# A change to a kernel

A Trainium2 kernel in Tile for eight cores. Each change is traced through the code before it is run; then its result is given, and at the end why.

## The inputs

From the reference program:

~~~python
kernel_name = 'mk_vit_tower_d1_tok_img1024_r4_1e1252'
~~~

The reference program's inputs, by name, type and shape, before any split over the cores:

~~~text
x: bfloat16 [8, 3, 256, 256]
L0_tok_scharr: bfloat16 [2, 1, 3, 3]
L0_attn_norm1_w: bfloat16 [256]
L0_attn_norm1_b: bfloat16 [256]
L0_attn_norm2_w: bfloat16 [256]
L0_attn_norm2_b: bfloat16 [256]
L0_attn_wq: bfloat16 [256, 256]
L0_attn_wk: bfloat16 [256, 256]
L0_attn_wv: bfloat16 [256, 256]
L0_attn_wo: bfloat16 [256, 256]
L0_attn_w1: bfloat16 [1024, 256]
L0_attn_b1: bfloat16 [1024]
L0_attn_w2: bfloat16 [256, 1024]
L0_attn_b2: bfloat16 [256]
L0_attn_ls1: bfloat16 [256]
L0_attn_ls2: bfloat16 [256]
L0_ffn_gate_w: bfloat16 [16, 256]
L0_ffn_w1: bfloat16 [16, 128, 256]
L0_ffn_w3: bfloat16 [16, 128, 256]
L0_ffn_w2: bfloat16 [16, 256, 128]
L0_ffn_sw1: bfloat16 [128, 256]
L0_ffn_sw3: bfloat16 [128, 256]
L0_ffn_sw2: bfloat16 [256, 128]
~~~

## The kernel

This version passes the check below.

~~~python
import numpy as np
from concourse import bass, mybir
F32 = mybir.dt.float32
F32R = mybir.dt.float32r
BF16 = mybir.dt.bfloat16
ALU = mybir.AluOpType
ACTF = mybir.ActivationFunctionType
AX = mybir.AxisListType
NEG = -1.0e30
EPS = 1e-5
GRAY = (0.2989, 0.587, 0.114)
def input_shard_spec():
    e8 = ("core_a", "core_b", "hbm")
    return {
        "x": (e8, None, None, None),
        "L0_attn_w1": (e8, None),
        "L0_attn_w2": (None, e8),
        "L0_ffn_w1": (e8, None, None),
        "L0_ffn_w3": (e8, None, None),
        "L0_ffn_w2": (e8, None, None),
    }
def _bf16(a):
    import ml_dtypes
    return np.ascontiguousarray(a).astype(ml_dtypes.bfloat16)
def _consts():
    p = np.arange(128)
    dst = p[:, None] - p[None, :]
    c = np.where((dst >= 0) & (dst < 125), 0.0, NEG)
    w = np.where(p[None, :] >= p[:, None] + 4, 0.0, NEG)
    inv = 1.0 / 10000.0 ** (np.arange(0, 16, 2, dtype=np.float32) / 16)
    fr = np.arange(256, dtype=np.float32)[:, None] * inv[None, :]
    emb = np.concatenate([fr, fr], axis=1)
    cos, sin = np.cos(emb), np.sin(emb)
    sgn = np.concatenate([-np.ones(8), np.ones(8)])
    cosT = np.tile(cos.T, (8, 1))
    sinT = np.tile((sin * sgn[None, :]).T, (8, 1))
    late = np.concatenate([w, c, w.T, c.T, cosT, sinT], axis=1)
    f = np.zeros((128, 26), np.float32)
    f[:, 0] = (p // 16) % 2 == 0
    f[:, 1] = (p // 16) % 2 == 1
    f[:, 2] = p % 32 == 16
    f[:, 3] = p % 32 == 0
    f[:, 4] = -0.5
    for dj in range(3):
        for ch in range(3):
            f[dj * 3 + ch, 8 + dj:26:3] = 0.5 * GRAY[ch]
            f[dj * 3 + ch, 6] = dj != 0
            f[dj * 3 + ch, 7] = dj != 2
    sel = np.kron(np.eye(8), np.ones((1, 128)))
    gs = []
    for g in GRAY:
        hi = float(_bf16(np.float32([g]))[0])
        gs += [hi, float(_bf16(np.float32([np.float32(g) - np.float32(hi)]))[0])]
    return _bf16(late), f, _bf16(sel), gs
class _InOrder:
    def __init__(self, tc, eng):
        self._tc, self._eng = tc, eng
    def __getattr__(self, name):
        f = getattr(self._eng, name)
        def call(*a, **k):
            r = f(*a, **k)
            return self._tc.keep_in_program_order(r)
        return call
def kernel(tc, ins, outs):
    nc = tc.nc
    ins = {k: v[tuple(slice(None) for _ in v.shape)] for k, v in ins.items()}
    out = outs[0][:, :, :]
    V, S, G, T = (_InOrder(tc, e) for e in (nc.vector, nc.scalar, nc.gpsimd, nc.tensor))
    GF = nc.gpsimd
    cl, cf, csel, gs = _consts()
    d_cl = nc.inline_tensor(cl, name="const_late")
    d_cf = nc.inline_tensor(cf, name="const_f")
    d_sel = nc.inline_tensor(csel, name="const_sel")
    x = ins["x"]
    grp = [list(range(8))]
    with (
        tc.sbuf_pool(name="sb", bufs=1) as sb,
        tc.sbuf_pool(name="rot", bufs=4) as rot,
        tc.psum_pool(name="ps", bufs=8) as psp,
        tc.tile_pool(name="dr", bufs=1, space=bass.MemoryType.DRAM) as drp,
    ):
        def st(name, shape, dt=BF16):
            return sb.tile(shape, dt, name=name)
        def bank(dt=F32):
            return psp.tile([128, 512 if dt in (F32, F32R) else 1024], dt, name="b", tag="b")
        xs = st("xs", [128, 3, 2, 256])
        xv = x.rearrange("b c (i p) w -> (b c) p i w", p=128)
        sch = ins["L0_tok_scharr"]
        scb = st("scb", [128, 18])
        xh = st("xh", [9, 2, 256])
        cF = st("cF", [128, 26], F32)
        cG = st("cG", [128, 6, 128])
        SP = _InOrder(tc, nc.sync)
        S.dma_start(out=scb[:], in_=bass.AP(sch.tensor, sch.offset, [[0, 128], [1, 18]]))
        S.preload_act_table(ACTF.Exp)
        SP.dma_start(out=xs[:, 0], in_=xv[0])
        SP.dma_start(out=xs[:, 1], in_=xv[1])
        SP.dma_start(out=xs[:, 2], in_=xv[2])
        SP.dma_start(out=cF[:], in_=d_cf[:, :])
        SP.dma_start(out=xh[:].rearrange("p r w -> p (r w)"),
                     in_=bass.AP(x.tensor, x.offset + 127 * 256 - 1, [[1, 3], [65536, 3], [1, 512]]))
        wq = st("wqn", [128, 4, 2, 256])
        def load_w(n):
            SP.dma_start(out=wq[:, n], in_=ins["L0_attn_" + ("wq", "wk", "wv", "wo")[n]].rearrange("(a p) d -> p a d", p=128))
        load_w(0)
        load_w(1)
        vec = st("vec", [8, 128])
        vec2 = st("vec2", [4, 128])
        vrow = {}
        def load_v(names):
            for n in names:
                r = len(vrow)
                vrow[n] = 2 * r
                t = vec[2 * r:2 * r + 2] if r < 4 else vec2[2 * r - 8:2 * r - 6]
                SP.dma_start(out=t, in_=ins["L0_attn_" + n].rearrange("(a p) -> a p", p=128))
        load_v(("norm1_w", "norm1_b", "ls1", "ls2"))
        load_w(2)
        sw = st("sw", [128, 3, 256])
        SP.dma_start(out=sw[:, 0], in_=ins["L0_ffn_sw1"][:, :])
        SP.dma_start(out=sw[:, 1], in_=ins["L0_ffn_sw3"][:, :])
        SP.dma_start(out=sw[:, 2].rearrange("p (a h) -> p a h", a=2),
                     in_=ins["L0_ffn_sw2"].rearrange("(a p) h -> p a h", p=128))
        gw = st("gw", [16, 256])
        SP.dma_start(out=gw[:], in_=ins["L0_ffn_gate_w"][:, :])
        mw = st("mw", [128, 2, 3, 256])
        SP.dma_start(out=mw[:, :, 0], in_=ins["L0_ffn_w1"].rearrange("e h d -> h e d"))
        SP.dma_start(out=mw[:, :, 1], in_=ins["L0_ffn_w3"].rearrange("e h d -> h e d"))
        for e in range(2):
            SP.dma_start(out=mw[:, e, 2].rearrange("p (a h) -> p a h", a=2),
                         in_=ins["L0_ffn_w2"][e].rearrange("(a p) h -> p a h", p=128))
        cL = st("cL", [128, 512 + 512])
        SP.dma_start(out=cL[:], in_=d_cl[:, :])
        fw1 = st("fw1", [128, 256])
        SP.dma_start(out=fw1[:], in_=ins["L0_attn_w1"][:, :])
        fw2 = st("fw2", [128, 2, 128])
        SP.dma_start(out=fw2[:], in_=ins["L0_attn_w2"].rearrange("(a p) f -> p a f", p=128))
        load_w(3)
        load_v(("norm2_w", "norm2_b"))
        zz = st("zz", [128, 256])
        sm4 = st("sm4", [128, 4, 128])
        gr = st("gr", [128, 2, 258], F32R)
        hb = st("hb", [9, 2, 2, 128], F32R)
        Mz = st("Mz", [128, 2, 2, 288])
        va = st("va", [128, 2, 16, 17])
        ones = st("ones", [1, 128])
        V.memset(zz[:], 0.0)
        V.memset(sm4[:], 0.0)
        V.memset(gr[:, :, 0:1].bitcast(F32), 0.0)
        V.memset(gr[:, :, 257:258].bitcast(F32), 0.0)
        V.memset(hb[:].bitcast(F32), 0.0)
        V.memset(va[:, :, :, 16:17], 1.0)
        V.memset(ones[:], 1.0)
        for k, off, val in ((0, 0, 1.0), (1, 1, 0.5), (2, 0, 0.5), (3, -1, 0.5)):
            G.affine_select(sm4[:, k], sm4[:, k], [[1, 128]], ALU.not_equal, val, base=-off, channel_multiplier=-1)
        ident = sm4[:, 0]
        b1r = st("b1r", [128, 128])
        brow = st("brow", [1, 2, 256])
        sel = st("sel", [128, 1024])
        xhm = st("xhm", [9, 2, 256], F32R)
        scf = st("scf", [128, 18], F32)
        for n in range(6):
            V.tensor_scalar(cG[:, n], ident, gs[n], None, ALU.mult)
        V.tensor_copy(scf[:], scb[:])
        bm = st("bm", [128, 6, 128], F32R)
        def spin(n):
            w_ = bank()
            for _ in range(n):
                T.matmul(w_[:, 0:256], zz[:, 0:128], zz[:], start=True, stop=True)
        def spinb(n, w_):
            for _ in range(n):
                T.matmul(w_[:, 0:256], zz[:, 0:128], zz[:], start=True, stop=True)
        spin(12)
        pgr = [bank(), bank()]
        for n in range(6):
            for i in range(2):
                T.matmul(pgr[i][:, 0:256], cG[:, n], xs[:, n // 2, i], start=n == 0, stop=n == 5)
        tmps = [st("bt%d" % q, [128, 128]) for q in range(6)]
        sc = lambda q, di: scf[:, (q // 3) * 9 + di * 3 + q % 3:(q // 3) * 9 + di * 3 + q % 3 + 1]
        for q in range(6):
            S.activation(tmps[q][:], sm4[:, 1], ACTF.Copy, scale=sc(q, 0))
        for i in range(2):
            S.copy(gr[:, i, 1:257], pgr[i][:, 0:256])
        def band(q, di):
            V.scalar_tensor_tensor(bm[:, q] if di == 2 else tmps[q][:], sm4[:, di + 1], sc(q, di), tmps[q][:], ALU.mult, ALU.add)
        hs = st("hs", [9, 18], F32)
        band(0, 1)
        band(1, 1)
        band(0, 2)
        band(2, 1)
        band(1, 2)
        V.tensor_tensor(hs[:], scb[0:9, :], cF[0:9, 8:26], ALU.mult)
        band(2, 2)
        with nc.allow_low_precision(reason="sums with one nonzero term"):
            for side, di, col in ((0, 2, 127), (1, 0, 0)):
                V.tensor_reduce(hb[:, side, :, col], hs[:].rearrange("p (o i j) -> p o i j", o=2, i=3)[:, :, di],
                                AX.X, ALU.add)
        for q in (3, 4):
            band(q, 1)
        for q in (3, 4):
            band(q, 2)
        V.memset(Mz[:], 0.0)
        tg = [st("tg%d" % k, [128, 128]) for k in range(2)]
        for k in range(2):
            G.tensor_scalar(tg[k][:], sm4[:, k + 2], sc(5, k + 1), None, ALU.mult)
        G.tensor_tensor(tg[0][:], tg[0][:], tg[1][:], ALU.add)
        G.tensor_tensor(bm[:, 5], tg[0][:], tmps[5][:], ALU.add)
        G.tensor_copy(xhm[:], xh[:])
        G.tensor_scalar(xhm[:, :, 0:1], xh[:, :, 0:1], cF[0:9, 6:7], None, ALU.mult)
        G.tensor_scalar(xhm[:, :, 255:256], xh[:, :, 255:256], cF[0:9, 7:8], None, ALU.mult)
        G.memset(b1r[:], 0.0)
        G.memset(sel[:], 0.0)
        G.dma_start(out=b1r[0:8], in_=ins["L0_attn_b1"].rearrange("(a p) -> a p", p=128))
        G.dma_start(out=brow[:, 0], in_=ins["L0_attn_b2"].rearrange("(a d) -> a d", a=1))
        G.dma_start(out=brow[:, 1], in_=ins["L0_attn_ls2"].rearrange("(a d) -> a d", a=1))
        G.dma_start(out=sel[0:8], in_=d_sel[:, :])
        eb = [bank() for _ in range(2)]
        ecol = lambda i, o: eb[i][:, o * 256:o * 256 + 256]
        wT = st("wT", [128, 4, 2, 256])
        wR = st("wR", [128, 2, 2, 256])
        def wtrans(n0, ns=2):
            wp = bank(BF16)
            for n in range(ns):
                for k in range(2):
                    for a in range(2):
                        T.transpose(wp[:, n * 512 + k * 256 + a * 128:n * 512 + k * 256 + a * 128 + 128],
                                    wq[:, n0 + n, a, k * 128:k * 128 + 128], ident)
            return wp
        def convmm(q, i):
            T.matmul(ecol(i, q // 3), bm[:, q], gr[:, i, q % 3:q % 3 + 256], start=q == 0, stop=True, skip_group_check=True)
        wqk = wtrans(0)
        S.copy(wT[:, 0:2].rearrange("p n k e -> p (n k e)"), wqk[:])
        identr = st("identr", [128, 128], F32R)
        V.tensor_copy(identr[:], ident)
        for q in range(3):
            for i in range(2):
                convmm(q, i)
        for i in range(2):
            for o in range(2):
                T.matmul(ecol(i, o), hb[:, i, o], xhm[:, 1 - i], start=False, stop=True, skip_group_check=True)
            for q in range(3, 6):
                convmm(q, i)
        wpv = wtrans(2, 1)
        h = st("h", [128, 2, 256], F32)
        ab = st("ab", [128, 2, 2, 256], F32)
        xin = st("xin", [128, 2, 256], F32R)
        xn = st("xn", [128, 2, 256])
        for i, o in ((0, 0), (0, 1), (1, 0), (1, 1)):
            S.activation(ab[:, i, o], ecol(i, o), ACTF.Abs)
        def bn(src, name):
            b = st("bn" + name, [128, 6], F32)
            V.bn_stats(b[:], src)
            return b
        def aggr(b, name):
            mv = st("mv" + name, [128, 2], F32)
            V.bn_aggr(mv[:], b[:])
            return mv
        def rpow(eng, dst, src, n):
            eng.tensor_tensor(dst, src, cF[:, 4:5].to_broadcast([128, n]), ALU.pow)
        def rstd(b, name):
            return rstd2(aggr(b, name), name)
        def rstd2(mv, name):
            ve = st("ve" + name, [128, 1], F32)
            r_ = st("r" + name, [128, 1], F32)
            V.tensor_scalar(ve[:], mv[:, 1:2], EPS, None, ALU.add)
            rpow(GF, r_[:], ve[:], 1)
            return mv, r_
        rr, mvs, ves = [], [], []
        def outer(i):
            mv = aggr(bns[i], "o%d" % i)
            ve = st("veo%d" % i, [128, 2], F32)
            r_ = st("rro%d" % i, [128, 2], F32)
            V.tensor_scalar(ve[:, 1:2], mv[:, 1:2], 1.0 + EPS, EPS * EPS, ALU.mult, ALU.add)
            V.tensor_scalar(ve[:, 0:1], mv[:, 1:2], EPS, None, ALU.add)
            rpow(G, r_[:, 1:2], ve[:, 1:2], 1)
            mvs.append(mv)
            ves.append(ve)
            rr.append(r_)
        V.tensor_tensor(h[:, 0], ab[:, 0, 0], ab[:, 0, 1], ALU.add)
        bns = [bn(h[:, 0], "0")]
        V.tensor_tensor(h[:, 1], ab[:, 1, 0], ab[:, 1, 1], ALU.add)
        outer(0)
        bns.append(bn(h[:, 1], "1"))
        outer(1)
        for i in range(2):
            rpow(G, rr[i][:, 0:1], ves[i][:, 0:1], 1)
        for i in range(2):
            G.tensor_scalar(xin[:, i], h[:, i], mvs[i][:, 0:1], rr[i][:, 0:1], ALU.subtract, ALU.mult)
        vecT = st("vecT", [128, 12], F32)
        def vtrans(src, r0, n):
            vp = bank(BF16)
            T.transpose(vp[:, 0:n], src[:], ident[0:n, 0:n])
            S.copy(vecT[:, r0:r0 + n], vp[:, 0:n])
        vtrans(vec, 0, 8)
        vc = lambda k, j: vecT[:, vrow[k] + j:vrow[k] + j + 1]
        def xnorm(i):
            V.tensor_scalar(xn[:, i], h[:, i], mvs[i][:, 0:1], rr[i][:, 1:2], ALU.subtract, ALU.mult)
        src = wqk[:].rearrange("p (h two e) -> p h two e", two=2, e=8)
        dst = wR[:].rearrange("p n k (h two e) -> p (n k h) two e", two=2, e=8)
        S.copy(dst[:, :, 0], src[:, :, 1])
        S.copy(dst[:, :, 1], src[:, :, 0])
        S.copy(wT[:, 2].rearrange("p k e -> p (k e)"), wpv[:, 0:512])
        swT = st("swT", [128, 768])
        gwT = st("gwT", [128, 2, 16], F32R)
        spin(5)
        sp = bank(BF16)
        for m in range(3):
            for dk in range(2):
                T.transpose(sp[:, m * 256 + dk * 128:m * 256 + dk * 128 + 128],
                            sw[:, m, dk * 128:dk * 128 + 128], ident)
        for dk in range(2):
            T.transpose(sp[:, 768 + dk * 16:768 + dk * 16 + 16], gw[:, dk * 128:dk * 128 + 128], ident[0:16, 0:16])
        S.copy(swT[:], sp[:, 0:768])
        ml = st("ml", [128, 2, 768])
        def mtrans(e):
            mp = bank(BF16)
            for m in range(3):
                for dk in range(2):
                    T.transpose(mp[:, m * 256 + dk * 128:m * 256 + dk * 128 + 128],
                                mw[:, e, m, dk * 128:dk * 128 + 128], ident)
            return mp
        mp0 = mtrans(0)
        S.copy(ml[:, 0], mp0[:, 0:768])
        mp1 = mtrans(1)
        xnorm(0)
        mWC = cL[:, 0:256]
        mC = cL[:, 128:256]
        mWCt = cL[:, 256:512]
        mCt = cL[:, 384:512]
        h1 = st("h1", [128, 2, 256])
        q0 = st("q0", [128, 2, 2, 256])
        kt = st("kt", [128, 2, 2, 256])
        tsl = [slice(0, 128), slice(128, 256)]
        def tr2(src, idm=None, dt=BF16):
            p = bank(dt)
            for dk in range(2):
                T.transpose(p[:, dk * 128:dk * 128 + 128], src[:, dk * 128:dk * 128 + 128], ident if idm is None else idm)
            return p
        def affine_v(p, dst, i, wk, bk):
            for dk in range(2):
                V.tensor_scalar(dst[:, dk, tsl[i]], p[:, dk * 128:dk * 128 + 128], vc(wk, dk), vc(bk, dk), ALU.mult, ALU.add)
        def qkmm(i):
            pb = [bank(), bank()]
            for u, wsrc in enumerate((wT, wR)):
                for n in range(2):
                    for et in range(2):
                        for dk in range(2):
                            c = (n * 2 + et) * 128
                            T.matmul(pb[u][:, c:c + 128], wsrc[:, n, dk, et * 128:et * 128 + 128], h1[:, dk, tsl[i]],
                                     start=dk == 0, stop=dk == 1)
            return pb
        def rope(i, pb):
            b3 = [128, 4, 128]
            ta = rot.tile(b3, BF16, name="ropa", tag="ropa")
            tb = rot.tile(b3, BF16, name="ropb", tag="ropb")
            qk = rot.tile(b3, BF16, name="qk", tag="qk")
            v4 = lambda t: t[:].rearrange("p (a t) -> p a t", a=4)
            V.tensor_tensor(ta[:], v4(pb[0]), cL[:, 512:768][:, tsl[i]].unsqueeze(1).to_broadcast(b3), ALU.mult)
            V.tensor_tensor(tb[:], v4(pb[1]), cL[:, 768:1024][:, tsl[i]].unsqueeze(1).to_broadcast(b3), ALU.mult)
            V.tensor_tensor(qk[:], ta[:], tb[:], ALU.add)
            for par in range(2):
                V.tensor_scalar(q0[:, :, par, tsl[i]], qk[:, 0:2], cF[:, par:par + 1], None, ALU.mult)
            for par in range(2):
                S.activation(kt[:, :, par, tsl[i]], qk[:, 2:4], ACTF.Identity, bias=cF[:, 2 + par:3 + par],
                             scale=cF[:, par:par + 1])
        def vmm(i, pv):
            for dk in range(2):
                T.matmul(pv[:, i * 256:i * 256 + 256], h1[:, dk, tsl[i]], wT[:, 2, dk], start=i == 0 and dk == 0, stop=True,
                         skip_group_check=True)
        def vcopy(i, pv):
            S.copy(va[:, i, :, 0:16], pv[:, i * 256:i * 256 + 256].rearrange("p (h e) -> p h e", e=16))
        p0 = tr2(xn[:, 0])
        affine_v(p0, h1, 0, "norm1_w", "norm1_b")
        xnorm(1)
        p1_ = tr2(xn[:, 1])
        pb0 = qkmm(0)
        for dk in range(2):
            S.activation(h1[:, dk, tsl[1]], p1_[:, dk * 128:dk * 128 + 128], ACTF.Identity, bias=vc("norm1_b", dk),
                         scale=vc("norm1_w", dk))
        S.copy(gwT[:].rearrange("p k e -> p (k e)"), sp[:, 768:800])
        S.copy(ml[:, 1], mp1[:, 0:768])
        for a in range(2):
            V.tensor_scalar(fw2[:, a], fw2[:, a], vc("ls2", a), None, ALU.mult)
        fl = st("fl", [128, 512])
        fp = bank(BF16)
        for dk in range(2):
            T.transpose(fp[:, dk * 128:dk * 128 + 128], fw1[:, dk * 128:dk * 128 + 128], ident)
            T.transpose(fp[:, 256 + dk * 128:256 + dk * 128 + 128], fw2[:, dk], ident)
        pb1 = qkmm(1)
        S.copy(fl[:], fp[:, 0:512])
        for a in range(2):
            V.tensor_scalar(wq[:, 3, a], wq[:, 3, a], vc("ls1", a), None, ALU.mult)
        rope(0, pb0)
        fall = st("fall", [128, 8, 512])
        mall = st("mall", [128, 8, 1536])
        b2l = st("b2l", [1, 256])
        GF.tensor_tensor(b2l[:], brow[:, 0], brow[:, 1], ALU.mult)
        at = st("at", [128, 2, 256])
        qm = st("qm", [128, 2, 2, 256])
        def mm1(o_, l, r_, first=False):
            T.matmul(o_, l, r_, start=first, stop=True, skip_group_check=True)
        def mview(i):
            return Mz[:, i, :, 16:272].rearrange("p e (a j r) -> p e j a r", a=2, j=4)[:, :, :, :, 0]
        def masks(bk, i, m):
            for j in range(len(bk)):
                w_ = m.shape[1]
                mm1(bk[j][:].rearrange("p (h s) -> p h s", s=w_), ident, m.unsqueeze(1).to_broadcast([128, 512 // w_, w_]))
        def pass1(i, ets, sb_, js=range(4)):
            ts = slice(i * 128, i * 128 + 128)
            nb = i + 1
            n = 0
            for et in ets:
                for par in range(2):
                    for j in js:
                        rows = slice(32 * j, 32 * j + 32)
                        mm1(sb_[j][:, n:n + 128 * nb], q0[rows, et, par, ts], kt[rows, et, par, 0:128 * nb], n == 0)
                    n += 128 * nb
            masks([sb_[j] for j in js], i, mWC if i else mC)
            return sb_
        def rowmax(i, ets, sb_, js):
            for j in js:
                o_ = mview(i)[:, :, j] if i == 0 else mview(i)[:, ets[0], j]
                src = sb_[j][:].rearrange("p (h s) -> p h s", s=128 * (i + 1))
                if i == 0:
                    src = src.rearrange("p (e a) s -> p e a s", e=2)
                V.tensor_reduce(o_, src, AX.X, ALU.max, negate=True)
        def shiftq(i, ets, mb, full=False):
            sl = [(et, par) for et in ets for par in range(2)]
            if full:
                for n, (et, par) in enumerate(sl):
                    mm1(mb[:, n * 128:n * 128 + 128], ident, q0[:, et, par, tsl[i]], n == 0)
            for n, (et, par) in enumerate(sl):
                mm1(mb[:, n * 128:n * 128 + 128], Mz[:, i, et, par * 144:par * 144 + 128], ident, n == 0 and not full)
        def addq(i, ets, mb, full=False):
            e0, e1 = ets[0], ets[-1] + 1
            d, m_ = qm[:, e0:e1, :, tsl[i]], mb[:, 0:256 * len(ets)].rearrange("p (e a t) -> p e a t", a=2, t=128)
            if full:
                S.copy(d, m_)
            else:
                V.tensor_tensor(d, m_, q0[:, e0:e1, :, tsl[i]], ALU.add)
        def scoreT(i, ets, qb, js=range(4)):
            ts = slice(i * 128, i * 128 + 128)
            n = 0
            for et in ets:
                for par in range(2):
                    for blk in range(i + 1):
                        for j in js:
                            rows = slice(32 * j, 32 * j + 32)
                            mm1(qb[j][:, n:n + 128], kt[rows, et, par, blk * 128:blk * 128 + 128], qm[rows, et, par, ts], n == 0)
                        n += 128
        pt = {k: st("pt%d%d" % k, [128, 4, 512]) for k in ((0, 0), (1, 0), (1, 1))}
        def expT(i, ets, qb, j):
            masks([qb[j]], i, mWCt if i else mCt)
            expo(i, ets, qb, j)
        def expo(i, ets, qb, j):
            S.activation(pt[i, ets[0]][:, j], qb[j][:], ACTF.Exp, scale=0.25)
        def pvmm(i, ets, po):
            nb = i + 1
            p_ = pt[i, ets[0]]
            for n, et in enumerate(ets):
                for j in range(4):
                    for par in range(2):
                        hd = n * 8 + j * 2 + par
                        for blk in range(nb):
                            c = ((n * 2 + par) * nb + blk) * 128
                            T.matmul(po[:, hd * 17:hd * 17 + 17], p_[:, j, c:c + 128], va[:, blk, et * 8 + j * 2 + par],
                                     start=blk == 0, stop=blk == nb - 1)
        def anorm(i, ets, po):
            nh = 8 * len(ets)
            pr = po[:, 0:nh * 17].rearrange("p (h e) -> p h e", e=17)
            rc = rot.tile([128, 16, 1], F32, name="rc", tag="rc")
            V.reciprocal(rc[:, 0:nh], pr[:, :, 16:17])
            yield
            e0 = ets[0] * 128
            V.tensor_tensor(at[:, i, e0:e0 + nh * 16].rearrange("p (h e) -> p h e", e=16), pr[:, :, 0:16],
                            rc[:, 0:nh].to_broadcast([128, nh, 16]), ALU.mult)
            yield
        aT = st("aT", [128, 2, 256])
        hx = st("hx", [128, 2, 256], F32R)
        xn2 = st("xn2", [128, 2, 256])
        h2 = st("h2", [128, 2, 256])
        gf = st("gf", [128, 2, 1024])
        hp = st("hp", [128, 2, 256], F32)
        def wo_tr(i, k, p):
            T.transpose(p[:, k * 64:k * 64 + 64].bitcast(BF16), at[:, i, k * 128:k * 128 + 128], ident)
        def wo_cp(i, p):
            (S.copy if i else V.tensor_copy)(aT[:, :, tsl[i]], p[:, 0:128].bitcast(BF16).rearrange("p (k t) -> p k t", k=2))
        def wo_mm(i, pw):
            for k in range(2):
                T.matmul(pw[:, 0:256], aT[:, k, tsl[i]], wT[:, 3, k], start=False, stop=k == 1)
        def wo_in(i, pw):
            T.matmul(pw[:, 0:256], identr[:], xin[:, i], start=True, stop=False)
        def resid(i, pw):
            b_ = bn(pw[:, 0:256], "2%d" % i)
            yield
            mv = aggr(b_, "2%d" % i)
            yield
            yield rstd2(mv, "2%d" % i)
        def hsum(i, pw):
            V.tensor_tensor(hx[:, i], pw[:, 0:256], h[:, i], ALU.add)
        def xnorm2(i, pw, mr):
            V.tensor_scalar(xn2[:, i], pw[:, 0:256], mr[0][:, 0:1], mr[1][:], ALU.subtract, ALU.mult)
        def ffn_bias(pf):
            for half in range(2):
                T.matmul(pf[half][:], b1r[:], sel[:, half * 512:half * 512 + 512], start=True, stop=True, skip_group_check=True)
        def tr2n(i, p):
            for dk in range(2):
                T.transpose(p[:, dk * 64:dk * 64 + 64].bitcast(BF16), xn2[:, i, dk * 128:dk * 128 + 128], ident)
            return p[:, 0:128].bitcast(BF16)
        def ffn_up(i, pf):
            for half in range(2):
                for z in range(4):
                    r = half * 4 + z
                    for dk in range(2):
                        mm1(pf[half][:, z * 128:z * 128 + 128], fall[:, r, dk * 128:dk * 128 + 128], h2[:, dk, tsl[i]])
        def gelu(i, pf):
            for half in range(2):
                S.activation(gf[:, i, half * 512:half * 512 + 512], pf[half][:], ACTF.Gelu)
        def ffn_down(i, half, pf2):
            if half == 0:
                T.matmul(pf2[:, 0:256], identr[:], hx[:, i], start=True, stop=False)
                T.matmul(pf2[:, 0:256], ones[:], b2l[:], start=False, stop=False)
            for r in range(4 * half, 4 * half + 4):
                T.matmul(pf2[:, 0:256], gf[:, i, r * 128:r * 128 + 128], fall[:, r, 256:512], start=False, stop=r == 7)
        xT = st("xT", [128, 2, 256])
        xTr = st("xTr", [128, 2, 256], F32R)
        cbs = st("cbs", [128, 2, 2048])
        PIECES = ((0, 0, 256), (1, 0, 256))
        res = [st("res%d" % k, [128, c1 - c0]) for k, (i, c0, c1) in enumerate(PIECES)]
        def ln3a(i, pf2):
            return rstd(bn(pf2[:, 0:256], "3%d" % i), "3%d" % i)
        def hcopy(i, pf2):
            S.copy(hp[:, i], pf2[:, 0:256])
        def xnorm3(i, pf2, mr):
            mv, r_ = mr
            xf = rot.tile([128, 256], F32R, name="xf", tag="xf")
            V.tensor_scalar(xf[:], pf2[:, 0:256], mv[:, 0:1], r_[:], ALU.subtract, ALU.mult)
            return xf
        def xtr(i, xf, p):
            for dk in range(2):
                T.transpose(p[:, dk * 128:dk * 128 + 128].bitcast(F32R), xf[:, dk * 128:dk * 128 + 128], identr[:])
            V.tensor_copy(xT[:, :, tsl[i]], p[:, 0:256].rearrange("p (k t) -> p k t", k=2))
        def xtr_r(i, p):
            S.copy(xTr[:, :, tsl[i]], p[:, 0:256].rearrange("p (k t) -> p k t", k=2))
        def gmm(i, pg):
            for dk in range(2):
                mm1(pg[:, i * 16:i * 16 + 16], xTr[:, dk, tsl[i]], gwT[:, dk], i == 0 and dk == 0)
        def gate(i, pg):
            f16 = lambda n, dt=F32, w=16: st(n + str(i), [128, w], dt)
            v8, lx, th, dn, ex, sm, cb = f16("v8", w=8), f16("lx"), f16("th"), f16("dn"), f16("ex"), f16("sm", w=1), f16("cb", BF16)
            L = pg[:, i * 16:i * 16 + 16]
            V.max(v8[:], L)
            yield cb
            V.tensor_scalar(lx[:], L, v8[:, 0:1], None, ALU.subtract)
            S.activation(th[:], lx[:], ACTF.Tanh, scale=0.5)
            yield cb
            V.tensor_scalar(dn[:], th[:], -1.0, 1.0, ALU.mult, ALU.add)
            yield cb
            V.reciprocal(dn[:], dn[:])
            yield cb
            V.scalar_tensor_tensor(ex[:], th[:], 1.0, dn[:], ALU.add, ALU.mult)
            yield cb
            V.scalar_tensor_tensor(ex[:], L, v8[:, 3:4], ex[:], ALU.is_ge, ALU.mult, accum_out=sm[:])
            yield cb
            V.reciprocal(sm[:], sm[:])
            yield cb
            V.tensor_scalar(cb[:], ex[:], sm[:], None, ALU.mult)
            yield cb
        def wexp(q):
            return [swT[:]] if q < 0 else [mall[:, 2 * q + z // 2, (z % 2) * 768:(z % 2) * 768 + 768] for z in range(4)]
        def up_begin(i, q, nb):
            if q < 0:
                b_ = nb()
                return [b_[:, 0:128], b_[:, 128:256]]
            return [nb()[:], nb()[:]]
        def up_half(i, q, ph, u):
            for z, w_ in enumerate(wexp(q)):
                for dk in range(2):
                    mm1(ph[u][:, z * 128:z * 128 + 128], w_[:, u * 256 + dk * 128:u * 256 + dk * 128 + 128],
                        xT[:, dk, tsl[i]], z == 0 and dk == 0 and (q >= 0 or u == 0))
        def silu(i, q, ph):
            n = 128 if q < 0 else 512
            si = rot.tile([128, 512], BF16, name="si", tag="si")
            S.activation(si[:, 0:n], ph[0], ACTF.Silu)
            return si
        def act(i, q):
            n = 128 if q < 0 else 512
            return st("ac%d_%d" % (i, q + 1), [128, n])
        def glu(i, q, ph, si):
            ac = act(i, q)
            V.tensor_tensor(ac[:], ph[1], si[:, 0:128 if q < 0 else 512], ALU.mult)
            return ac
        dcb = [drp.tile([16, 128], BF16, name="dcb%d" % i) for i in range(2)]
        scb_ = [st("cbT%d" % i, [16, 128]) for i in range(2)]
        def spread(i, cb, p):
            pv = p[0:16, 256 + i * 64:256 + i * 64 + 64].bitcast(BF16)
            T.transpose(pv, cb[:], ident)
            S.copy(scb_[i][:], pv)
            SP.dma_start(out=dcb[i][:], in_=scb_[i][:])
            for hf in range(2):
                src = dcb[i][8 * hf:8 * hf + 8, :]
                SP.dma_start(out=cbs[:, i, hf * 1024:hf * 1024 + 1024],
                             in_=src.rearrange("e t -> (e t)").unsqueeze(0).to_broadcast([128, 1024]))
        def weigh(i, q, ac):
            V.tensor_tensor(ac[:], ac[:], cbs[:, i, q * 512:q * 512 + 512], ALU.mult)
        def down(i, q, ac, acc, first=False, c0=0, c1=256):
            for z, w_ in enumerate(wexp(q)):
                mm1(acc[:, i * 256 + c0:i * 256 + c1], ac[:, z * 128:z * 128 + 128], w_[:, 512 + c0:512 + c1], first and z == 0)
        def finish(i, acc, res, c0=0, c1=256):
            V.tensor_tensor(res[:], acc[:, i * 256 + c0:i * 256 + c1], hp[:, i, c0:c1], ALU.add)
        both = (0, 1)
        pv = bank()
        vmm(0, pv)
        vmm(1, pv)
        wpo = wtrans(3, 1)
        sb0 = [bank() for _ in range(4)]
        vtrans(vec2, 8, 4)
        vcopy(0, pv)
        vcopy(1, pv)
        S.copy(wT[:, 3].rearrange("p k e -> p (k e)"), wpo[:, 0:512])
        pass1(0, both, sb0)
        rope(1, pb1)
        with tc.collective(replica_groups=grp, shared_outs=[fall[:], mall[:]], sems=2) as cc:
            s0, s1 = cc.sems
            i0 = cc.remote_dma_broadcast_einops(fall[:], fl[:], remote_sem=s0, repeat="R p f -> S p R f")
            i1 = cc.remote_dma_broadcast_einops(mall[:], ml[:].rearrange("p e f -> p (e f)"), remote_sem=s1,
                                                repeat="R p f -> S p R f")
            cc.wait_inc(s0, i0, acquire=[fall[:]])
            cc.wait_inc(s1, i1, acquire=[mall[:]])
        R = [bank() for _ in range(8)]
        B = [R[0], R[3], R[6], R[7], R[4], R[2], R[1], R[5]]
        e0, e1 = (0,), (1,)
        sb10 = [B[0], B[6], B[5], B[1]]
        qb0 = [B[4], B[7], B[2], B[3]]
        rowmax(0, both, sb0, range(4))
        pass1(1, e0, sb10)
        shiftq(0, both, B[4], True)
        addq(0, both, B[4], True)
        rowmax(1, e0, sb10, range(4))
        scoreT(0, both, qb0)
        for j in range(4):
            expT(0, both, qb0, j)
        shiftq(1, e0, B[4])
        sb11 = sb10
        pass1(1, e1, sb11, (0, 1))
        addq(1, e0, B[4])
        rowmax(1, e1, sb11, (0, 1))
        pass1(1, e1, sb11, (2, 3))
        rowmax(1, e1, sb11, (2, 3))
        qb10 = [B[7], B[2], B[3], B[4]]
        scoreT(1, e0, qb10)
        for j in range(4):
            expT(1, e0, qb10, j)
        B = [B[5], B[0], B[1], B[6], B[4], B[2], B[7], B[3]]
        shiftq(1, e1, B[1])
        addq(1, e1, B[1])
        qb11 = [B[3], B[0], B[6], B[5]]
        pvmm(0, both, B[2])
        an0 = anorm(0, both, B[2])
        next(an0)
        next(an0)
        scoreT(1, e1, qb11)
        expT(1, e1, qb11, 0)
        expT(1, e1, qb11, 1)
        expT(1, e1, qb11, 2)
        wo_tr(0, 0, B[7])
        wo_tr(0, 1, B[7])
        wo_cp(0, B[7])
        expT(1, e1, qb11, 3)
        wo_in(0, B[4])
        wo_mm(0, B[4])
        pvmm(1, e0, B[1])
        an1 = anorm(1, e0, B[1])
        rs0 = resid(0, B[4])
        next(rs0)
        next(an1)
        next(rs0)
        next(an1)
        mr0 = next(rs0)
        hsum(0, B[4])
        pf0, pf1 = [B[3], B[0]], [B[6], B[5]]
        ffn_bias(pf0)
        pvmm(1, e1, B[2])
        wo_tr(1, 0, B[7])
        S.preload_act_table(ACTF.Gelu)
        wo_in(1, B[1])
        ffn_bias(pf1)
        an1 = anorm(1, e1, B[2])
        next(an1)
        next(an1)
        xnorm2(0, B[4], mr0)
        wo_tr(1, 1, B[7])
        wo_cp(1, B[7])
        pn0 = tr2n(0, B[4])
        wo_mm(1, B[1])
        affine_v(pn0, h2, 0, "norm2_w", "norm2_b")
        rs1 = resid(1, B[1])
        next(rs1)
        next(rs1)
        mr1 = next(rs1)
        ffn_up(0, pf0)
        gelu(0, pf0)
        hsum(1, B[1])
        ffn_down(0, 0, B[2])
        xnorm2(1, B[1], mr1)
        pn1 = tr2n(1, B[4])
        affine_v(pn1, h2, 1, "norm2_w", "norm2_b")
        ffn_down(0, 1, B[2])
        mg0 = ln3a(0, B[2])
        ffn_up(1, pf1)
        gelu(1, pf1)
        S.preload_act_table(ACTF.Silu)
        xf0 = xnorm3(0, B[2], mg0)
        ffn_down(1, 0, B[7])
        ffn_down(1, 1, B[7])
        xtr(0, xf0, B[1])
        xtr_r(0, B[1])
        acc, misc = B[2], B[4]
        ring = [B[3], B[0], B[5], B[6], B[1], B[7]]
        turn = iter(range(10 ** 6))
        nb = lambda: ring[next(turn) % len(ring)]
        A, U, Z = {}, {}, {}
        def go_up(i, q, mid=None):
            ph = U[i, q] = up_begin(i, q, nb)
            up_half(i, q, ph, 0)
            if mid:
                mid()
            up_half(i, q, ph, 1)
        def go_silu(i, q):
            Z[i, q] = silu(i, q, U[i, q])
        def go_glu(i, q):
            A[i, q] = glu(i, q, U[i, q], Z[i, q])
        mg1 = ln3a(1, B[7])
        go_up(0, -1)
        gmm(0, misc)
        g0 = gate(0, misc)
        next(g0)
        next(g0)
        go_silu(0, -1)
        xf1 = xnorm3(1, B[7], mg1)
        go_up(0, 0)
        go_silu(0, 0)
        hcopy(0, B[2])
        hcopy(1, B[7])
        go_glu(0, -1)
        next(g0)
        next(g0)
        go_up(0, 1)
        ptr = nb()
        xtr(1, xf1, ptr)
        xtr_r(1, ptr)
        go_silu(0, 1)
        for _ in range(4):
            cb0 = next(g0)
        go_glu(0, 0)
        go_up(0, 2)
        spread(0, cb0, acc)
        go_glu(0, 1)
        gmm(1, misc)
        go_silu(0, 2)
        g1 = gate(1, misc)
        next(g1)
        next(g1)
        go_glu(0, 2)
        go_up(0, 3)
        go_silu(0, 3)
        for _ in range(4):
            next(g1)
        go_up(1, -1)
        go_silu(1, -1)
        next(g1)
        cb1 = next(g1)
        go_glu(0, 3)
        go_up(1, 0)
        go_silu(1, 0)
        go_glu(1, -1)
        go_glu(1, 0)
        spread(1, cb1, acc)
        go_up(1, 1)
        go_silu(1, 1)
        go_up(1, 2)
        go_silu(1, 2)
        for q in range(4):
            weigh(0, q, A[0, q])
        go_glu(1, 1)
        go_glu(1, 2)
        for q in (-1, 0, 1, 2, 3):
            down(0, q, A[0, q], acc, q < 0)
        go_up(1, 3)
        go_silu(1, 3)
        finish(0, acc, res[0])
        for q in range(3):
            weigh(1, q, A[1, q])
        go_glu(1, 3)
        weigh(1, 3, A[1, 3])
        for q in (-1, 0, 1, 2, 3):
            down(1, q, A[1, q], acc)
        finish(1, acc, res[1])
        ev = [st("ev%d" % k, [128, 8, c1 - c0]) for k, (i, c0, c1) in enumerate(PIECES)]
        with tc.collective(replica_groups=grp, shared_outs=[e[:] for e in ev], sems=2) as cc:
            inc = [cc.remote_dma_broadcast_einops(ev[k][:], res[k][:], remote_sem=cc.sems[k], repeat="R p f -> S p R f")
                   for k in range(2)]
            for k in range(2):
                cc.wait_inc(cc.sems[k], inc[k], acquire=[ev[k][:]])
        ov = out.rearrange("b (i p) d -> p b i d", p=128)
        SP.dma_start(out=ov[:, 0:4, 0], in_=ev[0][:, 0:4])
        G.dma_start(out=ov[:, 4:8, 0], in_=ev[0][:, 4:8])
        SP.dma_start(out=ov[:, :, 1], in_=ev[1][:])
~~~

## The check

Each version is built for the chip and then run in the instruction-level simulator with its race detector on. The run must end, and the outputs must be finite and agree with the reference within bounds. A version can fail by a data race, a semaphore race, a deadlock, NaN or inf, wrong values, a read of memory that it has not written, or a refusal by the build. The simulator fills memory that was never written with NaN and refuses most reads of bytes that still belong to an earlier tile. Tile gives a tile its slot at its first write; tiles of one tag take their slots in the order in which the code first writes them, while other ready work may be reordered; a deadlock over slots is found when the kernel is built. The race detector takes semaphore waits and drains, with what follows from them, as order. Queue order serves between TensorE's matmuls and transposes, except in the row-tile case below; on another engine it does not order a compute instruction's write after an earlier compute instruction's read, whatever the distance. It also counts as data races, when nothing orders them, two engines on one PSUM bank and 32-partition quadrant, reads included; two matmuls from different row tiles of one tiling mode into one bank and quadrant; and two Pool instructions in which different Q7 cores both read or both write the same 16 partitions, the cores being counted from each operand's start partition. A wait on an engine's compute instruction covers its earlier compute instructions. Most reads of SBUF or PSUM bytes last written under another tensor's name are refused, padding included.

## Change 1, to the kernel above

~~~diff
--- before.py
+++ after.py
@@ -104,16 +104,18 @@
             SP.dma_start(out=wq[:, n], in_=ins["L0_attn_" + ("wq", "wk", "wv", "wo")[n]].rearrange("(a p) d -> p a d", p=128))
         load_w(0)
         load_w(1)
-        vec = st("vec", [8, 128])
-        vec2 = st("vec2", [4, 128])
+        vec = st("vec", [4, 128])
+        nrm = st("nrm", [128, 4, 256])
         vrow = {}
-        def load_v(names):
-            for n in names:
-                r = len(vrow)
-                vrow[n] = 2 * r
-                t = vec[2 * r:2 * r + 2] if r < 4 else vec2[2 * r - 8:2 * r - 6]
-                SP.dma_start(out=t, in_=ins["L0_attn_" + n].rearrange("(a p) -> a p", p=128))
-        load_v(("norm1_w", "norm1_b", "ls1", "ls2"))
+        def load_n(k, n):
+            a = ins["L0_attn_" + n]
+            SP.dma_start(out=nrm[:, k], in_=bass.AP(a.tensor, a.offset, [[0, 128], [1, 256]]))
+        load_n(0, "norm1_w")
+        load_n(1, "norm1_b")
+        for n in ("ls1", "ls2"):
+            r = len(vrow)
+            vrow[n] = 2 * r
+            SP.dma_start(out=vec[2 * r:2 * r + 2], in_=ins["L0_attn_" + n].rearrange("(a p) -> a p", p=128))
         load_w(2)
         sw = st("sw", [128, 3, 256])
         SP.dma_start(out=sw[:, 0], in_=ins["L0_ffn_sw1"][:, :])
@@ -122,20 +124,21 @@
                      in_=ins["L0_ffn_sw2"].rearrange("(a p) h -> p a h", p=128))
         gw = st("gw", [16, 256])
         SP.dma_start(out=gw[:], in_=ins["L0_ffn_gate_w"][:, :])
+        cL = st("cL", [128, 512 + 512])
+        SP.dma_start(out=cL[:], in_=d_cl[:, :])
         mw = st("mw", [128, 2, 3, 256])
         SP.dma_start(out=mw[:, :, 0], in_=ins["L0_ffn_w1"].rearrange("e h d -> h e d"))
         SP.dma_start(out=mw[:, :, 1], in_=ins["L0_ffn_w3"].rearrange("e h d -> h e d"))
         for e in range(2):
             SP.dma_start(out=mw[:, e, 2].rearrange("p (a h) -> p a h", a=2),
                          in_=ins["L0_ffn_w2"][e].rearrange("(a p) h -> p a h", p=128))
-        cL = st("cL", [128, 512 + 512])
-        SP.dma_start(out=cL[:], in_=d_cl[:, :])
         fw1 = st("fw1", [128, 256])
         SP.dma_start(out=fw1[:], in_=ins["L0_attn_w1"][:, :])
         fw2 = st("fw2", [128, 2, 128])
         SP.dma_start(out=fw2[:], in_=ins["L0_attn_w2"].rearrange("(a p) f -> p a f", p=128))
         load_w(3)
-        load_v(("norm2_w", "norm2_b"))
+        load_n(2, "norm2_w")
+        load_n(3, "norm2_b")
         zz = st("zz", [128, 256])
         sm4 = st("sm4", [128, 4, 128])
         gr = st("gr", [128, 2, 258], F32R)
@@ -209,12 +212,8 @@
         G.tensor_scalar(xhm[:, :, 255:256], xh[:, :, 255:256], cF[0:9, 7:8], None, ALU.mult)
         G.memset(b1r[:], 0.0)
         G.memset(sel[:], 0.0)
-        G.dma_start(out=b1r[0:8], in_=ins["L0_attn_b1"].rearrange("(a p) -> a p", p=128))
-        G.dma_start(out=brow[:, 0], in_=ins["L0_attn_b2"].rearrange("(a d) -> a d", a=1))
-        G.dma_start(out=brow[:, 1], in_=ins["L0_attn_ls2"].rearrange("(a d) -> a d", a=1))
-        G.dma_start(out=sel[0:8], in_=d_sel[:, :])
-        eb = [bank() for _ in range(2)]
-        ecol = lambda i, o: eb[i][:, o * 256:o * 256 + 256]
+        eb = [bank() for _ in range(4)]
+        ecol = lambda i, o: eb[2 * i + o][:, 0:256]
         wT = st("wT", [128, 4, 2, 256])
         wR = st("wR", [128, 2, 2, 256])
         def wtrans(n0, ns=2):
@@ -225,20 +224,18 @@
                         T.transpose(wp[:, n * 512 + k * 256 + a * 128:n * 512 + k * 256 + a * 128 + 128],
                                     wq[:, n0 + n, a, k * 128:k * 128 + 128], ident)
             return wp
-        def convmm(q, i):
-            T.matmul(ecol(i, q // 3), bm[:, q], gr[:, i, q % 3:q % 3 + 256], start=q == 0, stop=True, skip_group_check=True)
         wqk = wtrans(0)
         S.copy(wT[:, 0:2].rearrange("p n k e -> p (n k e)"), wqk[:])
         identr = st("identr", [128, 128], F32R)
         V.tensor_copy(identr[:], ident)
-        for q in range(3):
-            for i in range(2):
-                convmm(q, i)
         for i in range(2):
-            for o in range(2):
+            for q in (0, 1, 2, 5, 3, 4) if i == 0 else range(6):
+                if q == 3 and i:
+                    T.matmul(ecol(i, 0), hb[:, i, 0], xhm[:, 1 - i], start=False, stop=True, skip_group_check=True)
+                T.matmul(ecol(i, q // 3), bm[:, q], gr[:, i, q % 3:q % 3 + 256],
+                         start=q == (0, 5 if i == 0 else 3)[q // 3], stop=True, skip_group_check=True)
+            for o in range(i, 2):
                 T.matmul(ecol(i, o), hb[:, i, o], xhm[:, 1 - i], start=False, stop=True, skip_group_check=True)
-            for q in range(3, 6):
-                convmm(q, i)
         wpv = wtrans(2, 1)
         h = st("h", [128, 2, 256], F32)
         ab = st("ab", [128, 2, 2, 256], F32)
@@ -254,46 +251,56 @@
             mv = st("mv" + name, [128, 2], F32)
             V.bn_aggr(mv[:], b[:])
             return mv
-        def rpow(eng, dst, src, n):
-            eng.tensor_tensor(dst, src, cF[:, 4:5].to_broadcast([128, n]), ALU.pow)
+        def rpow(eng, dst, src, a, b):
+            eng.tensor_scalar(dst, src, EPS if b is None else b, -0.5, ALU.add, ALU.pow)
         def rstd(b, name):
             return rstd2(aggr(b, name), name)
         def rstd2(mv, name):
-            ve = st("ve" + name, [128, 1], F32)
             r_ = st("r" + name, [128, 1], F32)
-            V.tensor_scalar(ve[:], mv[:, 1:2], EPS, None, ALU.add)
-            rpow(GF, r_[:], ve[:], 1)
+            rpow(GF, r_[:], mv[:, 1:2], None, None)
             return mv, r_
-        rr, mvs, ves = [], [], []
+        rr, rs, mvs, xt = [], [], [], []
+        n4 = lambda k: nrm[:, k]
         def outer(i):
             mv = aggr(bns[i], "o%d" % i)
-            ve = st("veo%d" % i, [128, 2], F32)
-            r_ = st("rro%d" % i, [128, 2], F32)
-            V.tensor_scalar(ve[:, 1:2], mv[:, 1:2], 1.0 + EPS, EPS * EPS, ALU.mult, ALU.add)
-            V.tensor_scalar(ve[:, 0:1], mv[:, 1:2], EPS, None, ALU.add)
-            rpow(G, r_[:, 1:2], ve[:, 1:2], 1)
+            ve = st("veo%d" % i, [128, 1], F32)
+            rr.append(st("rro%d" % i, [128, 1], F32))
+            rs.append(st("rso%d" % i, [128, 1], F32))
+            V.tensor_scalar(ve[:], mv[:, 1:2], 1.0 + EPS, EPS * EPS, ALU.mult, ALU.add)
+            G.tensor_tensor(rr[i][:], ve[:], cF[:, 4:5], ALU.pow)
             mvs.append(mv)
-            ves.append(ve)
-            rr.append(r_)
+        def weighed(i, src, mv, k, name):
+            t = rot.tile([128, 256], F32, name=name, tag="xt")
+            V.scalar_tensor_tensor(t[:], src, mv[:, 0:1], n4(k), ALU.subtract, ALU.mult)
+            return t
+        def xnorm(i):
+            V.scalar_tensor_tensor(xn[:, i], xt[i][:], rr[i][:], n4(1), ALU.mult, ALU.add)
         V.tensor_tensor(h[:, 0], ab[:, 0, 0], ab[:, 0, 1], ALU.add)
         bns = [bn(h[:, 0], "0")]
+        outer(0)
         V.tensor_tensor(h[:, 1], ab[:, 1, 0], ab[:, 1, 1], ALU.add)
-        outer(0)
+        xt.append(weighed(0, h[:, 0], mvs[0], 0, "xt0"))
+        xnorm(0)
         bns.append(bn(h[:, 1], "1"))
         outer(1)
+        xt.append(weighed(1, h[:, 1], mvs[1], 0, "xt1"))
         for i in range(2):
-            rpow(G, rr[i][:, 0:1], ves[i][:, 0:1], 1)
+            rpow(G, rs[i][:], mvs[i][:, 1:2], None, None)
+        G.dma_start(out=b1r[0:8], in_=ins["L0_attn_b1"].rearrange("(a p) -> a p", p=128))
+        G.dma_start(out=brow[:, 0], in_=ins["L0_attn_b2"].rearrange("(a d) -> a d", a=1))
+        G.dma_start(out=brow[:, 1], in_=ins["L0_attn_ls2"].rearrange("(a d) -> a d", a=1))
+        G.dma_start(out=sel[0:8], in_=d_sel[:, :])
         for i in range(2):
-            G.tensor_scalar(xin[:, i], h[:, i], mvs[i][:, 0:1], rr[i][:, 0:1], ALU.subtract, ALU.mult)
-        vecT = st("vecT", [128, 12], F32)
+            G.tensor_scalar(xin[:, i], h[:, i], mvs[i][:, 0:1], rs[i][:], ALU.subtract, ALU.mult)
+        b2l = st("b2l", [1, 256])
+        G.tensor_tensor(b2l[:], brow[:, 0], brow[:, 1], ALU.mult)
+        vecT = st("vecT", [128, 4], F32)
         def vtrans(src, r0, n):
             vp = bank(BF16)
             T.transpose(vp[:, 0:n], src[:], ident[0:n, 0:n])
             S.copy(vecT[:, r0:r0 + n], vp[:, 0:n])
-        vtrans(vec, 0, 8)
+        vtrans(vec, 0, 4)
         vc = lambda k, j: vecT[:, vrow[k] + j:vrow[k] + j + 1]
-        def xnorm(i):
-            V.tensor_scalar(xn[:, i], h[:, i], mvs[i][:, 0:1], rr[i][:, 1:2], ALU.subtract, ALU.mult)
         src = wqk[:].rearrange("p (h two e) -> p h two e", two=2, e=8)
         dst = wR[:].rearrange("p n k (h two e) -> p (n k h) two e", two=2, e=8)
         S.copy(dst[:, :, 0], src[:, :, 1])
@@ -318,10 +325,6 @@
                     T.transpose(mp[:, m * 256 + dk * 128:m * 256 + dk * 128 + 128],
                                 mw[:, e, m, dk * 128:dk * 128 + 128], ident)
             return mp
-        mp0 = mtrans(0)
-        S.copy(ml[:, 0], mp0[:, 0:768])
-        mp1 = mtrans(1)
-        xnorm(0)
         mWC = cL[:, 0:256]
         mC = cL[:, 128:256]
         mWCt = cL[:, 256:512]
@@ -335,9 +338,8 @@
             for dk in range(2):
                 T.transpose(p[:, dk * 128:dk * 128 + 128], src[:, dk * 128:dk * 128 + 128], ident if idm is None else idm)
             return p
-        def affine_v(p, dst, i, wk, bk):
-            for dk in range(2):
-                V.tensor_scalar(dst[:, dk, tsl[i]], p[:, dk * 128:dk * 128 + 128], vc(wk, dk), vc(bk, dk), ALU.mult, ALU.add)
+        def copy2(eng, p, dst, i):
+            eng(dst[:, :, tsl[i]], p[:, 0:256].rearrange("p (k t) -> p k t", k=2))
         def qkmm(i):
             pb = [bank(), bank()]
             for u, wsrc in enumerate((wT, wR)):
@@ -369,15 +371,14 @@
         def vcopy(i, pv):
             S.copy(va[:, i, :, 0:16], pv[:, i * 256:i * 256 + 256].rearrange("p (h e) -> p h e", e=16))
         p0 = tr2(xn[:, 0])
-        affine_v(p0, h1, 0, "norm1_w", "norm1_b")
+        copy2(V.tensor_copy, p0, h1, 0)
         xnorm(1)
+        pb0 = qkmm(0)
         p1_ = tr2(xn[:, 1])
-        pb0 = qkmm(0)
-        for dk in range(2):
-            S.activation(h1[:, dk, tsl[1]], p1_[:, dk * 128:dk * 128 + 128], ACTF.Identity, bias=vc("norm1_b", dk),
-                         scale=vc("norm1_w", dk))
+        mp0 = mtrans(0)
+        copy2(S.copy, p1_, h1, 1)
         S.copy(gwT[:].rearrange("p k e -> p (k e)"), sp[:, 768:800])
-        S.copy(ml[:, 1], mp1[:, 0:768])
+        S.copy(ml[:, 0], mp0[:, 0:768])
         for a in range(2):
             V.tensor_scalar(fw2[:, a], fw2[:, a], vc("ls2", a), None, ALU.mult)
         fl = st("fl", [128, 512])
@@ -386,14 +387,13 @@
             T.transpose(fp[:, dk * 128:dk * 128 + 128], fw1[:, dk * 128:dk * 128 + 128], ident)
             T.transpose(fp[:, 256 + dk * 128:256 + dk * 128 + 128], fw2[:, dk], ident)
         pb1 = qkmm(1)
+        mp1 = mtrans(1)
         S.copy(fl[:], fp[:, 0:512])
         for a in range(2):
             V.tensor_scalar(wq[:, 3, a], wq[:, 3, a], vc("ls1", a), None, ALU.mult)
         rope(0, pb0)
         fall = st("fall", [128, 8, 512])
         mall = st("mall", [128, 8, 1536])
-        b2l = st("b2l", [1, 256])
-        GF.tensor_tensor(b2l[:], brow[:, 0], brow[:, 1], ALU.mult)
         at = st("at", [128, 2, 256])
         qm = st("qm", [128, 2, 2, 256])
         def mm1(o_, l, r_, first=False):
@@ -497,8 +497,10 @@
             yield rstd2(mv, "2%d" % i)
         def hsum(i, pw):
             V.tensor_tensor(hx[:, i], pw[:, 0:256], h[:, i], ALU.add)
-        def xnorm2(i, pw, mr):
-            V.tensor_scalar(xn2[:, i], pw[:, 0:256], mr[0][:, 0:1], mr[1][:], ALU.subtract, ALU.mult)
+        def xw2(i, pw, mv):
+            return weighed(i, pw[:, 0:256], mv, 2, "xw%d" % i)
+        def xnorm2(i, t, mr):
+            V.scalar_tensor_tensor(xn2[:, i], t[:], mr[1][:], n4(3), ALU.mult, ALU.add)
         def ffn_bias(pf):
             for half in range(2):
                 T.matmul(pf[half][:], b1r[:], sel[:, half * 512:half * 512 + 512], start=True, stop=True, skip_group_check=True)
@@ -613,7 +615,6 @@
         vmm(1, pv)
         wpo = wtrans(3, 1)
         sb0 = [bank() for _ in range(4)]
-        vtrans(vec2, 8, 4)
         vcopy(0, pv)
         vcopy(1, pv)
         S.copy(wT[:, 3].rearrange("p k e -> p (k e)"), wpo[:, 0:512])
@@ -676,6 +677,7 @@
         next(rs0)
         next(an1)
         mr0 = next(rs0)
+        xw0 = xw2(0, B[4], mr0[0])
         hsum(0, B[4])
         pf0, pf1 = [B[3], B[0]], [B[6], B[5]]
         ffn_bias(pf0)
@@ -687,23 +689,24 @@
         an1 = anorm(1, e1, B[2])
         next(an1)
         next(an1)
-        xnorm2(0, B[4], mr0)
+        xnorm2(0, xw0, mr0)
         wo_tr(1, 1, B[7])
         wo_cp(1, B[7])
         pn0 = tr2n(0, B[4])
         wo_mm(1, B[1])
-        affine_v(pn0, h2, 0, "norm2_w", "norm2_b")
+        copy2(V.tensor_copy, pn0, h2, 0)
         rs1 = resid(1, B[1])
         next(rs1)
         next(rs1)
         mr1 = next(rs1)
+        xw1 = xw2(1, B[1], mr1[0])
         ffn_up(0, pf0)
         gelu(0, pf0)
         hsum(1, B[1])
         ffn_down(0, 0, B[2])
-        xnorm2(1, B[1], mr1)
+        xnorm2(1, xw1, mr1)
         pn1 = tr2n(1, B[4])
-        affine_v(pn1, h2, 1, "norm2_w", "norm2_b")
+        copy2(V.tensor_copy, pn1, h2, 1)
         ffn_down(0, 1, B[2])
         mg0 = ln3a(0, B[2])
         ffn_up(1, pf1)
~~~

### Trace

1. The diff, in order.
- Loads: `vec` shrinks to [4,128] (ls1, ls2 only) and `vec2` goes. New `nrm` [128,4,256] takes four broadcast DMAs, and `cL` loads earlier.
- Pool queue: the `b1r`, `brow` and `sel` DMAs move later.
- Convolution: `eb` grows from two PSUM tiles to four, one per (i, o), with a new matmul order.
- Norms: `rpow` becomes a two-op `tensor_scalar`. `outer`, `weighed` and `xnorm` use new tiles `rs`, `xt` (pool `rot`, tag "xt").
- `b2l` moves earlier; `vecT` becomes [128,4].
- Weights: the block `mp0 = mtrans(0)`, `S.copy(ml[:, 0], ...)`, `mp1 = mtrans(1)` moves. `affine_v` becomes `copy2`.
- FFN: `xw2` and `xnorm2` use `nrm[:,2]` and `nrm[:,3]`; `vtrans(vec2, 8, 4)` goes.

2. `load_n(k, n)` writes `nrm[:, k]` from `[[0, 128], [1, 256]]`: 128 copies of a 256-element row, into partitions 0..127. Reads are `n4(0)`, `n4(1)` in the outer norm and `n4(2)`, `n4(3)` in norm2. All four k are written (0, 1 early; 2, 3 after `load_w(3)`). The repeated source is allowed, since the Trainium skill's DMA page forbids repeats only in the destination. Closed.

3. `vec`: r=0 writes rows 0..1 (ls1), r=1 writes rows 2..3 (ls2). `vtrans(vec, 0, 4)` transposes [4,128] by `ident[0:4,0:4]` and fills `vecT[:, 0:4]`. Remaining `vc` users are `fw2` (ls2, columns 2 and 3) and `wq[:, 3]` (ls1, columns 0 and 1). Does any use of a norm name survive in `vc`? All four uses were in `affine_v` or the `S.activation` on `p1_`, and both are removed. Closed.

4. Convolution flags. i=0 runs q = 0,1,2,5,3,4: start at q=0 on `eb[0]` and at q=5 on `eb[1]`; then hb for o=0 and o=1, both start=False. i=1 runs q = 0,1,2 on `eb[2]` with start at 0. At q=3 the hb matmul for o=0 lands on `eb[2]`, then q=3 starts `eb[3]`, q=4 and 5 add, and hb for o=1 adds. Could one `first_mm` clear another group's bits? Each group now has its own 2 KiB bank, and the PSUM page makes the cleared region one bank by the written quadrants. All six q and one hb reach each i. The sums hold.

5. Slots for tag "b", eight, in first-write order: spin 1, pgr 2-3, wqk 4, eb 5-8, wpv 9, vp 10, spin 11, sp 12, p0 13, pb0 14-15, p1_ 16, mp0 17, fp 18, pb1 19-20, mp1 21, pv 22, wpo 23, sb0 24-27, R 28-35.
- Could wpv wait for ever? Spin 1 has no reader and ends, so it is free.
- vp and spin 11 take the pgr slots, freed by the `gr` copies.
- sp takes a slot from `eb`, freed by `Abs`, or from wqk, freed by the `wR` copies. Neither depends on sp.

6. Middle stretch. The TensorE order is p0, pb0, p1_, mp0, fp, pb1, mp1. The ScalarE order is swT, the `p1_` copy, gwT, ml[:,0], fl. The gwT copy frees sp, and needs nothing after p1_. At mp1 the live tiles are at most pb0 (2), fp, pb1 (2) and any of sp, p1_, mp0 about to be freed by ScalarE. p0 is freed by the VectorE copy. At sb0 the live ones are pb1 (2), pv, wpo and sb0 (4), which is eight, with pb0 freed by `rope(0, pb0)`. For that count mp1 must also be free, so its reader matters: which line reads mp1?

7. The search for mp1's reader. The passing kernel has `S.copy(ml[:, 0], mp0[:, 0:768])` after `mp0`, and `S.copy(ml[:, 1], mp1[:, 0:768])` after the gwT copy. The diff deletes the first, and turns the second into `S.copy(ml[:, 0], mp0[:, 0:768])`. The later hunk adds only `mp1 = mtrans(1)`, followed by `S.copy(fl[:], fp[:, 0:512])`.
- Could the copy sit between hunks? Unprinted lines there equal the passing kernel, and it writes `ml` nowhere else. The headers agree: 386,14 to 387,13 is one line added and two (`b2l`) removed; 613,7 to 615,6 is only the `vtrans` removal.
- So mp1 is never read, and `ml[:, 1]`, 768 bf16 per partition, is never written. For slots this is harmless: mp1 frees when its transposes end, so step 5 has no cycle.

8. Who reads `ml[:, 1]`? `cc.remote_dma_broadcast_einops(mall[:], ml[:].rearrange("p e f -> p (e f)"), ...)` reads all 1536 columns, columns 768..1535 being `ml[:, 1]`. `ml` is in pool `sb` with bufs=1 and its own name, so no other tile supplies these bytes; they are unwritten on every schedule. If the read is let through, the fill goes to `mall[:, r, 768:1536]`, which `wexp(q)` uses for z = 1 and 3. `up_half` matmuls then take that NaN as weights. The fault is certain; whether the broadcast itself is refused or the NaN is seen afterwards is not shown.

9. Norm operands. `rpow(GF, r_[:], mv[:, 1:2], None, None)` is a Pool `tensor_scalar` from SBUF with add EPS, then pow -0.5; no PSUM touches Pool. `weighed` takes `src` from SBUF or PSUM and `n4(k)` from SBUF, at most one PSUM tensor, as the PSUM page demands. `((h - mu) * w) * r + b` equals the old affine. Both SBUF tensor inputs start at partition 0, so the quadrant rule is met.

10. Tag "xt" has four slots and four tiles: xt0, xt1, xw0, xw1. No reuse is needed. `xw0` reads `B[4]` on VectorE before `tr2n(0, B[4])` writes it, and that order is a tile dependency which Tile tracks. `xw1` reads `B[1]` before `xtr(0, xf0, B[1])` writes it, likewise tracked. Closed.

11. `b2l` on the Pool queue reads `brow`, which two Pool DMAs write earlier in the code. `b2l` is read first in `ffn_down`, long after. SBUF growth is 2 KiB for `nrm` plus 4 KiB for "xt", which is small. No fault.

12. Weighing. Numerics, slots and operand legality close. The lone fault is certain: the transposes of the second expert's weights reach PSUM in `mp1` and no line carries them to `ml[:, 1]`, while the broadcast of `ml` takes those bytes. It is met first as a read of never-written memory, in the broadcast; NaN is the second way it could be reported.

Verdict before the run: it reads memory that it has not written, or goes out of bounds (chance of passing: 2 in 100).

### Result

The version was refused by the build.

~~~text
AssertionError: tensor_scalar on nc.gpsimd: op0=add and op1=pow must each be one of bypass, add, subtract, mult, max, min, is_equal, is_gt, is_ge, is_le, is_lt, the Pool engine's TENSOR_SCALAR op set (neuron-cc: NCC_IXCG966 "Instruction engine check failed (Pool)"; a bit-vector op pair is a Vector-engine-only form there, NCC_IBIR766). not_equal and the bit-vector ops run on nc.vector.tensor_scalar; divide, pow, mod and abs_max on neither engine's tensor_scalar
~~~

## Trying a fix

The build refuses a Pool `tensor_scalar` with op0=add and op1=pow. The changed `rpow` issues that pair, and `rstd2` passes it `GF` while the loop over `rs` passes it `G`, both Pool. Step 9 took the pair as legal. The unchanged kernel raised to -0.5 by `tensor_tensor` with `cF[:, 4:5]`, and the new `outer` still does. A repair needs var + EPS, then the power in an accepted form. Splitting inside `rpow` serves both callers and keeps the whole calculation on Pool, with `dst` holding the sum and no `ve` tile. No other printed Pool `tensor_scalar` uses pow. Separately, step 7 holds: `mp1` has no reader, so `ml[:, 1]` is unwritten when the broadcast takes it. The lost copy must return, now behind the moved `mtrans(1)`.

~~~diff
--- before.py
+++ after.py
@@ -253,5 +253,6 @@
             return mv
         def rpow(eng, dst, src, a, b):
-            eng.tensor_scalar(dst, src, EPS if b is None else b, -0.5, ALU.add, ALU.pow)
+            eng.tensor_scalar(dst, src, EPS if b is None else b, None, ALU.add)
+            eng.tensor_tensor(dst, dst, cF[:, 4:5], ALU.pow)
         def rstd(b, name):
             return rstd2(aggr(b, name), name)
@@ -390,4 +391,5 @@
         mp1 = mtrans(1)
         S.copy(fl[:], fp[:, 0:512])
+        S.copy(ml[:, 1], mp1[:, 0:768])
         for a in range(2):
             V.tensor_scalar(wq[:, 3, a], wq[:, 3, a], vc("ls1", a), None, ALU.mult)
~~~

Pool then receives a lone add and a `tensor_tensor` pow, the form `outer` uses; both operands are [128, 1] from partition 0, and Tile orders the in-place pair. The added copy writes all 768 columns of `ml[:, 1]` and holds `mp1` until ScalarE passes `fl`, which needs nothing later. At `sb0` the count stays eight once `mp1` is freed. The remaining risk is a fault behind the early refusal, in the slots or the new convolution order. Chance of passing: 82 in 100.

The patched version passed the check.

The run confirms both hunks together; neither was run alone, so it does not prove that the build or the simulator would have refused the missing copy. The patch cures the fault for the check and keeps the change, and the patched version was not run on a chip. It gives up the fused form, since each root taken through `rpow` now takes two Pool instructions. The add could also stand on VectorE, as `outer` does for `ve`.

## Why change 1 failed

The rule comes from the build's message: on Pool, both ops of a `tensor_scalar` must be in its listed set, whatever memory the operands are in. Before the change these lines were protected by `V.tensor_scalar(ve[:], mv[:, 1:2], EPS, None, ALU.add)` with a separate power. The second fault has its own rule: every byte that this `repeat=` broadcast of `ml` sends must have been written. `S.copy(ml[:, 1], mp1[:, 0:768])` had met it; how its loss would have been reported was not run.

On a chip. The build refuses this version, so no program exists and nothing reaches a chip.

The trace in hindsight. Step 9 went wrong. It closed the new `rpow` with "no PSUM touches Pool", which tests the memory but not whether Pool takes both ops in that instruction. The printed code gave a warning: the passing kernel's `tensor_scalar` calls used add, subtract and mult, it raised to -0.5 by `tensor_tensor` with a column of `cF`, and change 1 itself kept that form for `rr`.

Steps 7 and 8 hold on the missing reader and the missing writer. Step 12 is false where it says that operand legality closes and calls the missing copy the lone fault. The verdict named the read of unwritten memory, but a refusal by the build precedes any read in the simulator.

Step 4's closing count of one hb matmul for each `i` is wrong: each `i` gets two, one per output `o`, as its own list shows, and its finding on the banks does not turn on that count.

Step 5's order of first writes stands in the patched version. What step 7 says of the release of `mp1` does not carry over: its slot now waits for the added copy, and the build found no deadlock. Step 11's 4 KiB for "xt" is right (4 slots of 1 KiB).

To carry over. When a change fuses two ops into one `tensor_scalar` on Pool, check each op against that engine's op set for that instruction; pow accepted in `tensor_tensor` does not show it is accepted in `tensor_scalar`.
